# A change to a kernel

A Trainium2 kernel in Tile. Each change is traced through the code before it is run; then its result is given, and at the end why.

## The inputs

From the reference program:

~~~python
kernel_name = 'mk_pixart_seq_d2_seqx_r2_33bc91'
~~~

The reference program's inputs, by name, type and shape:

~~~text
x: float32 [8, 512, 512]
ctx_1024: float32 [8, 77, 512]
cond_1024: float32 [8, 512]
L0_xcond_Wq: float32 [512, 512]
L0_xcond_bq: float32 [512]
L0_xcond_Wkv: float32 [512, 1024]
L0_xcond_bkv: float32 [1024]
L0_xcond_Wp: float32 [512, 512]
L0_xcond_bp: float32 [512]
L0_xcond_Wss_q: float32 [512, 1024]
L0_xcond_bss_q: float32 [1024]
L0_xcond_Wss_kv: float32 [512, 1024]
L0_xcond_bss_kv: float32 [1024]
L1_xcond_W_mod: float32 [512, 3072]
L1_xcond_b_mod: float32 [3072]
L1_xcond_W_qkv: float32 [512, 1536]
L1_xcond_b_qkv: float32 [1536]
L1_xcond_W_proj: float32 [512, 512]
L1_xcond_b_proj: float32 [512]
L1_xcond_W_qc: float32 [512, 512]
L1_xcond_b_qc: float32 [512]
L1_xcond_W_kvc: float32 [512, 1024]
L1_xcond_b_kvc: float32 [1024]
L1_xcond_W_cproj: float32 [512, 512]
L1_xcond_b_cproj: float32 [512]
L1_xcond_W_mlp1: float32 [512, 2048]
L1_xcond_b_mlp1: float32 [2048]
L1_xcond_W_mlp2: float32 [2048, 512]
L1_xcond_b_mlp2: float32 [512]
~~~

## The kernel

This version passes the check below. Parts that the changes do not touch are left out, as marked.

~~~python
from collections import deque
from contextlib import ExitStack
from itertools import islice
import concourse.bass as bass
import concourse.tile as tile
from concourse import mybir
from concourse.bass import ts
from concourse.masks import make_identity
from concourse._compat import with_exitstack
F32 = mybir.dt.float32
I32 = mybir.dt.int32
AF = mybir.ActivationFunctionType
ALU = mybir.AluOpType
AX = mybir.AxisListType
PSUM = bass.MemoryType.PSUM
ENG = mybir.EngineType
P = 128
H = 512
KC = H // P
NH = 16
HD = H // NH
SCALE = HD ** -0.5
RSQRT_SEED = float(0x5F3759DF)
class Filler:
    def __init__(self):
        self.q = deque()
        self.done = set()
        self.credit = 0.0
        self.left = 0
        self.rate = 0.0
    def add(self, key, gen, n=4):
        self.q.append((key, gen))
        self.left += n
    def pace(self, slots):
        self.rate = self.left / slots
    def step(self):
        while self.q:
            key, gen = self.q[0]
            try:
                next(gen)
                self.left -= 1
                return True
            except StopIteration:
                self.done.add(key)
                self.q.popleft()
        return False
    def pump(self):
        self.credit += self.rate
        while self.credit >= 1.0:
            self.credit -= 1.0
            if not self.step():
                self.credit = 0.0
                return
    def need(self, key):
        while key not in self.done:
            assert self.q, key
            if not self.step():
                break
        assert key in self.done, key
    def drain(self):
        while self.step():
            pass
@with_exitstack
def tile_pixart_block(ctx: ExitStack, tc: tile.TileContext, a: dict, out: bass.AP):
    nc = tc.nc
    x, ctx_in, cond = a["x"], a["ctx_1024"], a["cond_1024"]
    B, N, _ = x.shape
    S = ctx_in.shape[1]
    NT = N // P
    MLP = a["L1_xcond_W_mlp1"].shape[1]
    MC = MLP // P
    const = ctx.enter_context(tc.tile_pool(name="const", bufs=1))
    xpool = ctx.enter_context(tc.tile_pool(name="xres", bufs=3))
    dram = ctx.enter_context(tc.tile_pool(name="dram", bufs=1, space=bass.MemoryType.DRAM))
    wpool = ctx.enter_context(tc.tile_pool(name="weights", bufs=5))
    rowp = ctx.enter_context(tc.tile_pool(name="rows", bufs=2))
    small = ctx.enter_context(tc.tile_pool(name="small", bufs=4))
    def load_w(name, u, rows=False, pool=wpool):
# ... lines 79 to 87 left out
    ident = const.tile([P, P], F32, name="ident")
    make_identity(nc, ident)
    pick = const.tile([P, NT, HD // NT, NT], F32, name="pick")
    nc.vector.memset(pick, 0.0)
    for t in range(NT):
# ... lines 93 to 105 left out
    mod_l1 = const.tile([P, 24, B], F32, name="mod_l1")
# ... lines 107 to 109 left out
    def bias_cols(name, n=1, at=0):
        c = col_at[name] + at
        return bcol[:, c : c + n]
    def mod_unit(wname, bname, u, dst, psp, tag, gate=None, plus_one=False):
        w = load_w(wname, u)
        ps = psp.tile([P, H], F32, tag=tag, name=f"mod_ps_{wname}_{u}")
        if gate is not None:
# ... lines 117 to 125 left out
        for j in range(KC):
            for k in range(KC):
                nc.tensor.matmul(
                    ps[:, j * B : (j + 1) * B], lhsT=w[:, k, ts(j, P)], rhs=csT[:, k, :],
# ... lines 130 to 132 left out
        nc.vector.tensor_tensor(
            d,
            ps[:, : KC * B].rearrange("p (j b) -> p j b", b=B),
            bias_cols(bname, KC, KC * u).unsqueeze(2).to_broadcast([P, KC, B]),
# ... lines 137 to 140 left out
    def mod_pair(wname, bname, dst, pool, psp):
        for u in range(2):
# ... lines 143 to 150 left out
            nc.scalar.copy(m, ps[:B, :])
            pt = psp.tile([P, H], F32, tag="ps", name=f"modT_ps_{wname}_{u}")
            for j in range(KC):
                nc.tensor.transpose(pt[:, ts(j, B)], m[:, ts(j, P)], ident[:B, :B])
            bias = bias_cols(bname, KC, KC * u)
            if u == 0:
                nc.vector.tensor_scalar(bias, bias, 1.0, None, ALU.add)
            nc.vector.tensor_tensor(
                dst[:, ts(u, KC), :],
                pt[:, : KC * B].rearrange("p (j b) -> p j b", b=B),
                bias.unsqueeze(2).to_broadcast([P, KC, B]),
                ALU.add,
            )
    R = B * S
    CT = -(-R // P)
    RL = R - (CT - 1) * P
    def load_context(pool):
        cx = pool.tile([P, CT, H], F32, tag="cx", bufs=1, name="cx")
        rows = ctx_in.rearrange("b s h -> (b s) h")
        nc.scalar.dma_start(
            out=cx[:, : CT - 1, :],
            in_=rows[: (CT - 1) * P, :].rearrange("(t p) h -> p t h", p=P),
        )
        nc.scalar.dma_start(out=cx[:RL, CT - 1, :], in_=rows[(CT - 1) * P :, :])
        return cx
    x_src = {
        "x": [x[b] for b in range(B)],
        "a": [dram.tile([N, H], F32, name=f"xa_{b}") for b in range(B)],
        "c": [dram.tile([N, H], F32, name=f"xc_{b}") for b in range(B)],
# ... lines 180 to 186 stand in the diff
            ph, b = x_order[len(x_sb)]
            t = xpool.tile([P, NT, H], F32, tag="x", name=f"x_{ph}{b}")
            nc.scalar.dma_start(out=t, in_=x_src[ph][b].rearrange("(t p) d -> p t d", p=P))
            x_sb[ph, b] = t
    kv_x = tc.alloc_tile_pool(name="kv_x", bufs=1)
    sp = tc.alloc_tile_pool(name="setup", bufs=1)
    with tc.tile_pool(name="setup_ps", bufs=2, space=PSUM) as spp:
        c_sb = sp.tile([B, H], F32, name="c_sb")
        nc.scalar.dma_start(out=c_sb, in_=cond)
        cx = load_context(sp)
        brow = sp.tile([n_cols, P], F32, name="brow")
        for name, n in col_names:
            at = col_at[name]
            nc.scalar.dma_start(
# ... lines 201 to 206 left out
        nc.tensor.transpose(bp[:, :n_cols], brow, ident[:n_cols, :n_cols])
        nc.vector.tensor_copy(bcol, bp[:, :n_cols])
        for name in ("L0_xcond_bq", "L1_xcond_b_qkv", "L1_xcond_b_qc"):
            nc.vector.tensor_scalar(
                bias_cols(name, KC), bias_cols(name, KC), SCALE, None, ALU.mult
            )
        cp = spp.tile([P, H], F32, tag="ps", name="csT_ps")
        for k in range(KC):
            nc.tensor.transpose(cp[:, ts(k, B)], cs[:, ts(k, P)], ident[:B, :B])
# ... lines 216 to 219 left out
        next_x()
        w_l0 += [load_w("L0_xcond_Wq", 0), load_w("L0_xcond_Wp", 0)]
    def ln_stats(tiles, rows, eps, nm):
        return run(ln_stats_pieces(tiles, rows, eps, nm))
    def ln_stats_pieces(tiles, rows, eps, nm):
        n = len(tiles)
        mv = small.tile([P, NT, 2], F32, tag="mv", name=f"mv_{nm}")
        for i, t in enumerate(tiles):
            st = small.tile([P, 6], F32, tag="st", name=f"st_{nm}_{i}")
            nc.vector.bn_stats(st[:rows], t)
            nc.vector.bn_aggr(mv[:rows, i, :], st[:rows])
            if i % 2:
                yield
        return mv, rsqrt(mv[:rows, :n, 1], eps, nm, n)
    def rsqrt(var, eps, nm, n):
        rows = var.shape[0]
        v = small.tile([P, CT], F32, tag="ln_v", name=f"lnv_{nm}")
        y = small.tile([P, CT], F32, tag="ln_y", name=f"lny_{nm}")
        t = small.tile([P, CT], F32, tag="ln_t", name=f"lnt_{nm}")
        v, y, t = v[:rows, :n], y[:rows, :n], t[:rows, :n]
        nc.vector.tensor_scalar(v, var, eps, None, ALU.add)
        nc.vector.tensor_scalar(
            y.bitcast(I32), v.bitcast(I32), -0.5, RSQRT_SEED, ALU.mult, ALU.add
        )
        nc.vector.tensor_scalar(v, v, -0.5, None, ALU.mult)
        for _ in range(3):
            nc.vector.tensor_tensor(t, y, y, ALU.mult)
            nc.vector.tensor_tensor(t, t, v, ALU.mult)
            nc.vector.scalar_tensor_tensor(y, t, 1.5, y, ALU.add, ALU.mult)
        return y
    def normalise(dst, src, mv, y, i, rows):
        nc.vector.tensor_scalar(
            dst, src, mv[:rows, i, 0:1], y[:rows, i : i + 1], ALU.subtract, ALU.mult
        )
    def ln_T(b, eps, nm, pool, psp, res, scale=None, shift=None, bufs=5, tag="t", fine=False):
        xb = x_sb[nm, b]
        pieces = ln_stats_pieces([xb[:, t, :] for t in range(NT)], P, eps, f"{nm}{b}")
        if fine:
            mv, y = yield from pieces
            yield
        else:
            mv, y = run(pieces)
        xh = pool.tile([P, NT, H], F32, tag="xh", bufs=1, name=f"xh_{nm}{b}")
        for t in range(NT):
            normalise(xh[:, t, :], xb[:, t, :], mv, y, t, P)
            if fine and t % 2:
                yield
        for k in range(KC):
            pt = psp.tile([P, H], F32, tag=tag, name=f"lnT_ps_{nm}{b}_{k}")
            for t in range(NT):
                nc.tensor.transpose(pt[:, ts(t, P)], xh[:, t, ts(k, P)], ident)
            o = pool.tile([P, N], F32, tag="xnT", bufs=bufs, name=f"xnT_{nm}{b}_{k}")
            if scale is None:
                nc.scalar.copy(o, pt)
            else:
                nc.scalar.activation(
                    o, pt, AF.Identity, bias=shift[:, k, b : b + 1], scale=scale[:, k, b : b + 1]
                )
            res.append(o)
            yield
    def mm_T(ps, w, j, xT):
        for k in range(KC):
            nc.tensor.matmul(
                ps, lhsT=w[:, k, ts(j, P)], rhs=xT[k], start=(k == 0), stop=(k == KC - 1)
            )
            yield
    def mm_N(ps, w, xT, cols):
        for k in range(KC):
            nc.tensor.matmul(
                ps, lhsT=xT[k][:, cols], rhs=w[:, k, :], start=(k == 0), stop=(k == KC - 1)
            )
            yield
    def run(gen):
        while True:
            try:
                next(gen)
            except StopIteration as stop:
                return stop.value
    def add_residual(b, t, ps, b_row, gate, pool, nm):
        tmp = pool.tile([P, H], F32, tag="res", bufs=2, name=f"res_{nm}{b}_{t}")
        nc.vector.tensor_tensor(tmp, ps, b_row, ALU.add)
        xt = x_sb[nm, b][:, t, :]
        if gate is not None:
            nc.gpsimd.tensor_tensor(tmp, tmp, gate, ALU.mult)
        nc.gpsimd.tensor_tensor(xt, xt, tmp, ALU.add)
        nc.sync.dma_start(out=x_dst[nm][b][ts(t, P), :], in_=xt)
    def gate_rows(gate, b, pool, nm, bufs=2):
# ... lines 307 to 310 left out
        wide = pool.tile([P, KC, P], F32, tag="res", bufs=2, name=f"wide_{name}")
# ... lines 312 to 318 left out
    def normalise_m(b):
        xb = [x_sb["m", 0][:, t, :] for t in range(NT)]
        mv, y = run(ln_stats_pieces(xb, P, 1e-6, f"m{b}"))
        for t in range(NT):
            normalise(xb[t], xb[t], mv, y, t, P)
    with tc.tile_pool(name="ps_s", bufs=2, space=PSUM) as ps_s:
        def cross_phase(nm, eps, w, names, modulated, work, prep, cx, stack, between=None, ending=None):
            w_k, w_v, w_q, w_o = w
            bq, bkv, bo_row = names
            HB = R // 2
            kT = work.tile([P, KC, R], F32, tag="ckT", bufs=1, name=f"ckT_{nm}")
            vs = work.tile([S, B, H], F32, tag="cv", bufs=1, name=f"cv_{nm}")
            cT = prep.tile([P, KC, R], F32, tag="cT", bufs=1, name=f"cT_{nm}")
            mv = small.tile([P, CT, 2], F32, tag="cmv", bufs=1, name=f"cmv_{nm}")
# ... lines 333 to 335 left out
                bn = small.tile([P, 6], F32, tag="st", name=f"cst_{nm}_{t}")
# ... lines 337 to 341 left out
            for k in range(KC):
                pt = ps_s.tile([P, 2, H], F32, tag="s", name=f"cT_ps_{nm}{k}")
                pt = pt.rearrange("p r h -> p (r h)")
# ... lines 345 to 360 left out
            for t, n in enumerate(parts):
                pv = ps_m.tile([P, H], F32, tag="m", name=f"cv_ps_{nm}{t}")
# ... lines 363 to 371 left out
            for j in range(KC):
                for g in range(2):
                    pk = ps_m.tile([P, H], F32, tag="m", name=f"ckT_ps_{nm}{j}_{g}")
# ... lines 375 to 383 left out
            work = stack.enter_context(tc.tile_pool(name=f"work_{nm}", bufs=2))
            fill = Filler()
            st = [dict(xT=[], q={}, o=[]) for _ in range(B)]
            def queries(b, fc):
                pq = ps_m.tile([P, H], F32, tag="m", name=f"q_ps_{nm}{b}_{fc}")
                yield from mm_T(pq, w_q, fc, st[b]["xT"])
                qT = work.tile([P, N], F32, tag="qT", bufs=2, name=f"qT_{nm}{b}_{fc}")
                nc.scalar.activation(
                    qT, pq, AF.Identity, bias=bias_cols(bq, 1, fc), scale=SCALE
                )
                st[b]["q"][fc] = qT
            def project(b, t):
                pr = ps_m.tile([P, H], F32, tag="m", name=f"proj_ps_{nm}{b}_{t}")
                yield from mm_N(pr, w_o, st[b]["o"], ts(t, P))
                add_residual(b, t, pr, bo_row, None, work, nm)
                if t == NT - 1 and between is not None:
                    between(b)
            def scores(b, fc):
                nmf = f"{nm}{b}_{fc}"
                qT = st[b]["q"].pop(fc)
                sc = [ps_s.tile([P, 2, H], F32, tag="s", name=f"s_{nmf}_{i}") for i in range(2)]
                for t in range(NT):
                    for h in range(4):
                        nc.tensor.matmul(
                            sc[h // 2][:, h % 2, ts(t, S)],
                            lhsT=qT[ts(h, HD), ts(t, P)], rhs=kT[ts(h, HD), fc, ts(b, S)],
# ... lines 410 to 412 left out
                for i in range(2):
                    sv = sc[i][:, :, : NT * S].rearrange("p r (t s) -> p r t s", s=S)
                    mx = small.tile([P, 2, NT], F32, tag="mx", name=f"mx_{nmf}_{i}")
                    nc.vector.tensor_reduce(mx, sv, AX.X, ALU.max)
                    p = work.tile([P, 2, NT, S], F32, tag="p", bufs=4, name=f"p_{nmf}_{i}")
                    nc.vector.tensor_tensor(
                        p, sv, mx.unsqueeze(3).to_broadcast([P, 2, NT, S]), ALU.subtract
                    )
                    nc.scalar.activation(p, p, AF.Exp)
                    sm = small.tile([P, 2, NT], F32, tag="sums", name=f"sm_{nmf}_{i}")
                    nc.vector.tensor_reduce(sm, p, AX.X, ALU.add)
                    nc.vector.reciprocal(sm, sm)
                    nc.vector.tensor_tensor(
                        p, p, sm.unsqueeze(3).to_broadcast([P, 2, NT, S]), ALU.mult
                    )
                    ps.append(p)
                return ps
            def outputs(b, fc, ps):
                nmf = f"{nm}{b}_{fc}"
                pTs = []
                for h in range(4):
                    if h % 2 == 0:
                        pTs.append(
                            work.tile([S, 2, H], F32, tag="pT", bufs=2, name=f"pT_{nmf}_{h}")
                        )
                    pp = ps_m.tile([P, H], F32, tag="t", name=f"pT_ps_{nmf}_{h}")
                    for t in range(NT):
                        nc.tensor.transpose(pp[:S, ts(t, P)], ps[h // 2][:, h % 2, t, :], ident)
                    nc.scalar.copy(pTs[-1][:, h % 2, :], pp[:S, :])
                    fill.pump()
                po = ps_m.tile([P, H], F32, tag="m", name=f"o_ps_{nmf}")
                for h in range(4):
                    nc.tensor.matmul(
                        po[ts(h, HD), :],
                        lhsT=vs[:, b, fc * P + h * HD : fc * P + (h + 1) * HD],
                        rhs=pTs[h // 2][:, h % 2, :],
                        start=True, stop=True,
                    )
                o = work.tile([P, H], F32, tag="oT", bufs=7, name=f"oT_{nmf}")
                nc.vector.tensor_scalar(o, po, bias_cols(bkv, 1, KC + fc), None, ALU.add)
                st[b]["o"].append(o)
            def prelude(b):
                if modulated:
                    return ln_T(
                        b, eps, nm, work, ps_m, st[b]["xT"], mod_q[:, 0:KC, :], mod_q[:, KC:, :]
                    )
                return ln_T(b, eps, nm, work, ps_m, st[b]["xT"])
            units = [(b, fc) for b in range(B) for fc in range(KC)]
            run(prelude(0))
            run(queries(0, 0))
            fill.done.add(("q", 0, 0))
            before, ln = None, {}
            for n, (b, fc) in enumerate(units):
                if fc == 0:
                    next_x()
                fill.need(("q", b, fc))
                now = (b, fc, scores(b, fc))
                if n + 1 < len(units):
                    fill.add(("q", *units[n + 1]), queries(*units[n + 1]))
                if b > 0:
                    fill.add(("o", b - 1, fc), project(b - 1, fc))
                if fc in (1, 2) and b + 1 < B:
                    ln[b + 1] = ln.get(b + 1) or prelude(b + 1)
                    fill.add(("ln", b + 1, fc), islice(ln[b + 1], KC // 2), 2)
                fill.rate = 1.0
                if before is not None:
                    outputs(*before)
                fill.drain()
                before = now
            fill.drain()
            if ending is not None:
                ending()
            outputs(*before)
            for t in range(NT):
# ... lines 487 to 547 stand in the diff
                    nc.tensor.transpose(
                        pt[: 4 * NT, :P], self.nmx.rearrange("p h t -> p (h t)"), ident
                    )
# ... lines 551 to 588 stand in the diff
                        self.po = ps_o.tile([P, H], F32, tag="o", name=f"o_ps_{self.nm}")
                    vt = st[self.b]["v"][k]
                    for h in range(4):
                        nc.tensor.matmul(
                            self.po[ts(h, HD), :],
                            lhsT=vt[:, self.fc * P + h * HD : self.fc * P + (h + 1) * HD],
                            rhs=self.e[k][h // 2][:, h % 2, :],
                            start=(k == 0), stop=(k == NT - 1),
                        )
                def sums(self):
                    pz = ps_m.tile([P, H], F32, tag="m", name=f"z_ps_{self.nm}")
                    for t in range(NT):
                        for h in range(4):
                            nc.tensor.matmul(
                                pz[ts(h, HD), :P],
                                lhsT=pick[:, t].rearrange("p r t -> p (r t)"),
                                rhs=self.acc[h // 2][:, h % 2, ts(t, P)],
                                start=(t == 0), stop=(t == NT - 1),
                            )
# ... lines 608 to 616 stand in the diff
                            out=self.rb[ts(h, HD), :],
                            in_=d[h, :NT, :].rearrange("t q -> (t q)").partition_broadcast(HD),
                        )
                def finish(self):
# ... lines 621 to 689 stand in the diff
                dict(plus_one=False), dict(plus_one=True), dict(gate=gate_m),
            ]
            if b < len(args):
                mod_unit("L1_xcond_W_mod", "L1_xcond_b_mod", b, mod_l1, ps_m, "m", **args[b])
        with ExitStack() as stack:
            ps_m = stack.enter_context(tc.tile_pool(name="ps_x", bufs=2, space=PSUM))
            stack.enter_context(tc.manual_schedule(engines={ENG.PE}))
            bo = load_row("L0_xcond_bp", 0, "bo")
            names = ("L0_xcond_bq", "L0_xcond_bkv", bo)
# ... lines 699 to 707 stand in the diff
        with tc.tile_pool(name="kv_c", bufs=1) as kv, ExitStack() as stack:
            ps_m = stack.enter_context(tc.tile_pool(name="ps_c", bufs=2, space=PSUM))
            stack.enter_context(tc.manual_schedule(engines={ENG.PE}))
            w_c = [load_w("L1_xcond_W_kvc", 0), load_w("L1_xcond_W_kvc", 1),
                   load_w("L1_xcond_W_qc", 0), load_w("L1_xcond_W_cproj", 0)]
            bo = load_row("L1_xcond_b_cproj", 0, "bo")
            names = ("L1_xcond_b_qc", "L1_xcond_b_kvc", bo)
            prep = tc.alloc_tile_pool(name="prep_c", bufs=1)
            cx = load_context(prep)
            cross_phase(
                "c", 1e-6, w_c, names, False, kv, prep, cx, stack, ending=lambda: normalise_m(0)
            )
        w_m1 = {u: load_w("L1_xcond_W_mlp1", u) for u in (0, 2, 1, 3)}
    w_m2 = [load_w("L1_xcond_W_mlp2", 0, rows=True)]
    bo_row = load_row("L1_xcond_b_mlp2", 0, "bo")
    with tc.tile_pool(name="mlp", bufs=1) as mlp, tc.tile_pool(
        name="mlp_w", bufs=MC // KC - 1
    ) as mlp_w, tc.tile_pool(
        name="ps_q", bufs=6, space=PSUM
    ) as ps_q, tc.tile_pool(
        name="ps_t", bufs=2, space=PSUM
    ) as ps_t, tc.manual_schedule(engines=None):
# ... lines 730 to 732 left out
        FH, N2, H2 = MC // 2, N // 2, H // 2
        mod_scale, mod_shift = mod_l1[:, 4 * KC : 5 * KC, :], mod_l1[:, 3 * KC : 4 * KC, :]
        hT = mlp.tile([P, MC, N], F32, name="hT")
        a1, a2, a4 = [mlp.tile([P, 2, FH * P], F32, name=f"w1_s{i}") for i in (1, 2, 4)]
        t1, t2, t4 = [mlp.tile([P, FH, H2], F32, name=f"w2_t{i}") for i in (1, 2, 4)]
        xT = xpool.tile([P, KC, N], F32, tag="x", name="xT_m")
        h1 = xpool.tile([P, FH, N2], F32, tag="x", name="h_s1")
        h2 = mlp.tile([P, FH, N2], F32, name="h_s2")
        x_cur = x_sb["m", 0]
        xc = x_cur.rearrange("p t (k n) -> p t k n", k=2)
        add, sub = ALU.add, ALU.subtract
        def w1(half, k, j):
            return w_m1[half * 2 + j // KC][:, 2 * k : 2 * k + 2, ts(j % KC, P)]
        def w2(half, c, j):
            return w_m2[half * 2 + j // KC][:, j % KC, ts(c, H2)]
        def sums_w1(j):
            at = (slice(None), slice(None), ts(j, P))
            nc.vector.tensor_tensor(a1[at], w1(1, 0, j), w1(1, 1, j), add)
            nc.vector.tensor_tensor(a2[at], a1[at], w1(0, 0, j), sub)
            nc.vector.tensor_tensor(a4[at], w1(0, 1, j), a2[at], sub)
# ... lines 753 to 758 left out
        def load_x(b):
            nc.sync.dma_start(out=x_cur, in_=x_src["m"][b].rearrange("(t p) d -> p t d", p=P))
        def transpose_x(b, k):
            pt = ps_t.tile([P, H], F32, tag="t", name=f"lnT_ps_m{b}_{k}")
            for t in range(NT):
                nc.tensor.transpose(pt[:, ts(t, P)], x_cur[:, t, ts(k, P)], ident)
            nc.scalar.activation(
                xT[:, k, :], pt, AF.Identity,
                bias=mod_shift[:, k, b : b + 1], scale=mod_scale[:, k, b : b + 1],
            )
        def sums_x():
            x11, x12 = xT[:, 0:2, :N2], xT[:, 0:2, N2:]
            x21, x22 = xT[:, 2:4, :N2], xT[:, 2:4, N2:]
            nc.vector.tensor_tensor(xc[:, 0], x12, x11, sub)
            nc.vector.tensor_tensor(xc[:, 1], x22, xc[:, 0], sub)
            nc.vector.tensor_tensor(xc[:, 3], x21, xc[:, 1], sub)
            nc.vector.tensor_tensor(xc[:, 2], x22, x12, sub)
        class Quad:
            BANKS = {1: (0, 0), 6: (0, 1), 5: (1, 0), 7: (1, 1), 2: (2, 0), 4: (2, 1), 3: (3, 0)}
            def __init__(self, nm):
                self.nm = nm
                self.banks = {}
            def product(self, i, pairs):
                n, half = self.BANKS[i]
                if n not in self.banks:
                    self.banks[n] = ps_q.tile(
                        [P, 2, N2], F32, tag="q", name=f"q_ps_{self.nm}_{n}"
                    )
                for k, (lhsT, rhs) in enumerate(pairs):
                    nc.tensor.matmul(
                        self.banks[n][:, half], lhsT=lhsT, rhs=rhs,
                        start=(k == 0), stop=(k == len(pairs) - 1),
                    )
            def add(self, dst, i, src):
                n, half = self.BANKS[i]
                nc.vector.tensor_tensor(dst, self.banks[n][:, half], src, add)
# ... lines 795 to 815 left out
        def hidden(b):
            rows = lambda w, at=None: [w[:, k] if at is None else w[:, k, at] for k in range(2)]
            first, second = slice(0, N2), slice(N2, N)
# ... lines 819 to 849 left out
        def outputs(b, after):
# ... lines 851 to 854 left out
            pieces = {}
            def load_piece(n):
                t, r, c = order[n]
                xr = mlp.tile([P, H2], F32, tag="xr", bufs=4, name=f"xr_{b}_{n}")
                nc.sync.dma_start(out=xr, in_=x_src["m"][b][ts(t + 2 * r, P), ts(c, H2)])
                pieces[t, r, c] = xr
            def result(t, r, c, make):
                n = order.index((t, r, c))
                dst = mlp.tile([P, H2], F32, tag="res", bufs=3, name=f"res_m{b}_{n}")
                bias = bo_row[:, ts(c, H2)]
                make(dst)
                nc.vector.tensor_tensor(dst, dst, bias, add)
                xr = pieces.pop((t, r, c))
# ... lines 868 to 950 left out
~~~

## The check

Each version is built for the chip and then run in the instruction-level simulator with its race detector on. The run must end, and the outputs must be finite and agree with the reference within bounds. A version can fail by a data race, a semaphore race, a deadlock, NaN or inf, wrong values, a read of memory that it has not written, or a refusal by the build. The simulator fills memory that was never written with NaN and refuses most reads of bytes that still belong to an earlier tile. Tile gives a tile its slot at its first write; tiles of one tag take their slots in the order in which the code first writes them, while other ready work may be reordered; a deadlock over slots is found when the kernel is built.

## Change 1, to the kernel above

~~~diff
--- before.py
+++ after.py
@@ -180,7 +180,7 @@
         "m": [dram.tile([N, H], F32, name=f"xm_{b}") for b in range(B)],
     }
     x_dst = {"x": x_src["a"], "a": x_src["c"], "c": x_src["m"], "m": [out[b] for b in range(B)]}
-    x_order = [(ph, b) for ph in "xacm" for b in range(B)]
+    x_order = [(ph, b) for ph in "xacm" for b in range(B if ph in "xc" else 1)]
     x_sb = {}
     def next_x():
         if len(x_sb) < len(x_order):
@@ -487,61 +487,130 @@
                 run(project(B - 1, t))
         def self_phase(w, bo_row, work):
             w_q, w_k, w_v, w_o = w
-            fill = Filler()
-            st = [dict(xT=[], v=[], o=[], qk={}) for _ in range(B)]
+            st = [dict(xT=[], v={}, o=[], q={}, k={}, x={}) for _ in range(B)]
             bias = "L1_xcond_b_qkv"
-            def prelude(b):
-                return ln_T(
-                    b, 1e-6, "a", work, ps_m, st[b]["xT"],
-                    mod_l1[:, KC : 2 * KC, :], mod_l1[:, 0:KC, :], tag="m", fine=True,
+            x_cur = x_sb["a", 0]
+            mbs = [xpool.tile([P, 4, N], F32, tag="x", name=f"mb_a{i}") for i in range(2)]
+            later = []
+            def flush():
+                while later:
+                    later.pop(0)()
+            def load_x(b):
+                nc.scalar.dma_start(
+                    out=x_cur, in_=x_src["a"][b].rearrange("(t p) d -> p t d", p=P)
                 )
+            def load_tile(b, t):
+                xr = work.tile([P, H], F32, tag="xr", bufs=2, name=f"xr_a{b}_{t}")
+                nc.scalar.dma_start(out=xr, in_=x_src["a"][b][ts(t, P), :])
+                st[b]["x"][t] = xr
+            def ln_pieces(b):
+                xb = [x_cur[:, t, :] for t in range(NT)]
+                mv, y = yield from ln_stats_pieces(xb, P, 1e-6, f"a{b}")
+                yield
+                for t in range(NT):
+                    normalise(xb[t], xb[t], mv, y, t, P)
+                    if t % 2:
+                        yield
+            def transpose_x(b, k):
+                pt = ps_m.tile([P, H], F32, tag="m", name=f"lnT_ps_a{b}_{k}")
+                for t in range(NT):
+                    nc.tensor.transpose(pt[:, ts(t, P)], x_cur[:, t, ts(k, P)], ident)
+                o = work.tile([P, N], F32, tag="xnT", bufs=5, name=f"xnT_a{b}_{k}")
+                nc.scalar.activation(
+                    o, pt, AF.Identity,
+                    bias=mod_l1[:, k, b : b + 1], scale=mod_l1[:, KC + k, b : b + 1],
+                )
+                st[b]["xT"].append(o)
             def values(b, t):
                 pv = ps_m.tile([P, H], F32, tag="m", name=f"v_ps_{b}_{t}")
-                yield from mm_N(pv, w_v, st[b]["xT"], ts(t, P))
-                vt = work.tile([P, H], F32, tag="v", bufs=8, name=f"v_{b}_{t}")
-                nc.scalar.copy(vt, pv)
-                st[b]["v"].append(vt)
-            def queries_keys(b, fc):
+                for i, _ in enumerate(mm_N(pv, w_v, st[b]["xT"], ts(t, P))):
+                    if i == KC - 1:
+                        vt = work.tile([P, H], F32, tag="v", bufs=6, name=f"v_{b}_{t}")
+                        nc.scalar.copy(vt, pv)
+                        st[b]["v"][t] = vt
+                    yield
+            def queries(b, fc):
                 pq = ps_m.tile([P, H], F32, tag="m", name=f"q_ps_a{b}_{fc}")
-                yield from mm_T(pq, w_q, fc, st[b]["xT"])
-                qT = work.tile([P, N], F32, tag="qT", bufs=4, name=f"qT_a{b}_{fc}")
-                nc.scalar.activation(qT, pq, AF.Identity, bias=bias_cols(bias, 1, fc), scale=SCALE)
+                for i, _ in enumerate(mm_T(pq, w_q, fc, st[b]["xT"])):
+                    if i == KC - 1:
+                        qT = work.tile([P, N], F32, tag="qT", name=f"qT_a{b}_{fc}")
+                        nc.scalar.activation(
+                            qT, pq, AF.Identity, bias=bias_cols(bias, 1, fc), scale=SCALE
+                        )
+                        st[b]["q"][fc] = qT
+                    yield
+            def keys(b, fc):
                 pk = ps_m.tile([P, H], F32, tag="m", name=f"k_ps_a{b}_{fc}")
-                yield from mm_T(pk, w_k, fc, st[b]["xT"])
-                kT = work.tile([P, N], F32, tag="kT", bufs=4, name=f"kT_a{b}_{fc}")
-                nc.scalar.activation(kT, pk, AF.Identity, bias=bias_cols(bias, 1, KC + fc))
-                st[b]["qk"][fc] = (qT, kT)
+                for i, _ in enumerate(mm_T(pk, w_k, fc, st[b]["xT"])):
+                    if i == KC - 1:
+                        kT = work.tile([P, N], F32, tag="kT", name=f"kT_a{b}_{fc}")
+                        nc.scalar.activation(
+                            kT, pk, AF.Identity, bias=bias_cols(bias, 1, KC + fc)
+                        )
+                        st[b]["k"][fc] = kT
+                    yield
             def project(b, t):
                 if t == 0:
                     st[b]["g"] = gate_rows(gate_a, b, work, "a")
                 pr = ps_m.tile([P, H], F32, tag="m", name=f"proj_ps_a{b}_{t}")
-                yield from mm_N(pr, w_o, st[b]["o"], ts(t, P))
-                add_residual(b, t, pr, bo_row, st[b]["g"], work, "a")
+                for i, _ in enumerate(mm_N(pr, w_o, st[b]["o"], ts(t, P))):
+                    if i == KC - 1:
+                        xr = st[b]["x"].pop(t)
+                        tmp = work.tile([P, H], F32, tag="res", bufs=2, name=f"res_a{b}_{t}")
+                        nc.vector.tensor_tensor(tmp, pr, bo_row, ALU.add)
+                        nc.gpsimd.tensor_tensor(tmp, tmp, st[b]["g"], ALU.mult)
+                        nc.gpsimd.tensor_tensor(xr, xr, tmp, ALU.add)
+                        def store():
+                            nc.sync.dma_start(out=x_dst["a"][b][ts(t, P), :], in_=xr)
+                            if t + 2 < NT:
+                                load_tile(b, t + 2)
+                        later.append(store)
+                    yield
             class Group:
-                def __init__(self, b, fc):
-                    self.b, self.fc, self.nm = b, fc, f"a{b}_{fc}"
+                def __init__(self, n):
+                    self.b, self.fc = divmod(n, KC)
+                    self.nm = f"a{self.b}_{self.fc}"
+                    self.mb = mbs[n % 2]
                     self.e = {}
-                def banks(self, what):
-                    return [
-                        ps_s.tile([P, 2, H], F32, tag="s", name=f"{what}_{self.nm}_{i}")
+                def scores(self, k):
+                    qT, kT = st[self.b]["q"][self.fc], st[self.b]["k"][self.fc]
+                    sc = [
+                        ps_s.tile([P, 2, H], F32, tag="s", name=f"sT{k}_{self.nm}_{i}")
                         for i in range(2)
                     ]
-                def maxima(self, t):
-                    qT, kT = st[self.b]["qk"][self.fc]
-                    if t == 0:
-                        self.nmx = small.tile(
-                            [P, 4, NT], F32, tag="nmx", name=f"nmx_{self.nm}"
-                        )
-                    sc = self.banks(f"s{t}")
                     for h in range(4):
                         nc.tensor.matmul(
                             sc[h // 2][:, h % 2, :],
-                            lhsT=qT[ts(h, HD), ts(t, P)], rhs=kT[ts(h, HD), :],
+                            lhsT=kT[ts(h, HD), ts(k, P)], rhs=qT[ts(h, HD), :],
                             start=True, stop=True,
                         )
+                    self.e[k] = [
+                        work.tile([P, 2, N], F32, tag="e", bufs=12, name=f"e_{self.nm}_{k}_{i}")
+                        for i in range(2)
+                    ]
+                    if k == 1:
+                        self.mx = [
+                            work.tile([P, 2, N], F32, tag="mx", bufs=2, name=f"mx_{self.nm}_{i}")
+                            for i in range(2)
+                        ]
                     for i in range(2):
+                        nc.scalar.copy(self.e[k][i], sc[i])
+                        if k:
+                            nc.vector.tensor_tensor(
+                                self.mx[i], sc[i], self.e[0][i] if k == 1 else self.mx[i], ALU.max
+                            )
+                def maxima(self):
+                    self.nmx = small.tile([P, 4, NT], F32, tag="nmx", name=f"nmx_{self.nm}")
+                    for i in range(2):
+                        pt = ps_s.tile([P, 2, H], F32, tag="s", name=f"mT_{self.nm}_{i}")
+                        for h in range(2):
+                            for t in range(NT):
+                                nc.tensor.transpose(
+                                    pt[:, h, ts(t, P)], self.mx[i][:, h, ts(t, P)], ident
+                                )
                         nc.vector.tensor_reduce(
-                            self.nmx[:, 2 * i : 2 * i + 2, t], sc[i], AX.X, ALU.max, negate=True
+                            self.nmx[:, 2 * i : 2 * i + 2, :],
+                            pt.rearrange("p h (t k) -> p h t k", k=P), AX.X, ALU.max, negate=True,
                         )
                 def spread(self):
                     pt = ps_m.tile([P, H], F32, tag="m", name=f"mxT_ps_{self.nm}")
@@ -551,38 +620,26 @@
                     row = small.tile([4 * NT, P], F32, tag="mxT", bufs=2, name=f"mxT_{self.nm}")
                     nc.scalar.copy(row, pt[: 4 * NT, :P])
                     d = dram.tile([4, N], F32, tag="mx", bufs=4, name=f"mxd_{self.nm}")
-                    nc.sync.dma_start(
-                        out=d.rearrange("h (t q) -> (h t) q", q=P), in_=row
-                    )
-                    self.mb = work.tile([P, 4, N], F32, tag="mb", bufs=2, name=f"mb_{self.nm}")
+                    nc.sync.dma_start(out=d.rearrange("h (t q) -> (h t) q", q=P), in_=row)
                     nc.sync.dma_start(
                         out=self.mb.rearrange("p h n -> p (h n)"),
                         in_=d.rearrange("h n -> (h n)").partition_broadcast(P),
                     )
                 def weights(self, k):
-                    qT, kT = st[self.b]["qk"][self.fc]
-                    sc = self.banks(f"sT{k}")
-                    for h in range(4):
-                        nc.tensor.matmul(
-                            sc[h // 2][:, h % 2, :],
-                            lhsT=kT[ts(h, HD), ts(k, P)], rhs=qT[ts(h, HD), :],
-                            start=True, stop=True,
-                        )
-                    es = []
                     for i in range(2):
-                        e = work.tile([P, 2, N], F32, tag="e", bufs=8, name=f"e_{self.nm}_{k}_{i}")
-                        nc.vector.tensor_tensor(e, sc[i], self.mb[:, 2 * i : 2 * i + 2, :], ALU.add)
+                        e = self.e[k][i]
+                        nc.gpsimd.tensor_tensor(e, e, self.mb[:, 2 * i : 2 * i + 2, :], ALU.add)
                         nc.scalar.activation(e, e, AF.Exp)
-                        es.append(e)
-                    self.e[k] = es
+                def accumulate(self, k):
                     if k == 1:
                         self.acc = [
                             work.tile([P, 2, N], F32, tag="acc", bufs=2, name=f"acc_{self.nm}_{i}")
                             for i in range(2)
                         ]
-                    for i in range(2 if k else 0):
-                        nc.gpsimd.tensor_tensor(
-                            self.acc[i], self.e[0][i] if k == 1 else self.acc[i], es[i], ALU.add
+                    for i in range(2):
+                        nc.vector.tensor_tensor(
+                            self.acc[i], self.e[0][i] if k == 1 else self.acc[i],
+                            self.e[k][i], ALU.add,
                         )
                 def outputs(self, k):
                     if k == 0:
@@ -608,9 +665,7 @@
                     r = small.tile([P, P], F32, tag="rz", bufs=2, name=f"rz_{self.nm}")
                     nc.vector.reciprocal(r, pz[:, :P])
                     d = dram.tile([4, HD, P], F32, tag="rz", bufs=4, name=f"rzd_{self.nm}")
-                    nc.sync.dma_start(
-                        out=d.rearrange("h c q -> (h c) q"), in_=r
-                    )
+                    nc.sync.dma_start(out=d.rearrange("h c q -> (h c) q"), in_=r)
                     self.rb = work.tile([P, N], F32, tag="rb", bufs=2, name=f"rb_{self.nm}")
                     for h in range(4):
                         nc.sync.dma_start(
@@ -621,69 +676,108 @@
                     o = work.tile([P, N], F32, tag="oT", bufs=6, name=f"oT_{self.nm}")
                     nc.vector.tensor_tensor(o, self.po, self.rb, ALU.mult)
                     st[self.b]["o"].append(o)
-            groups = [Group(b, fc) for b in range(B) for fc in range(KC)]
-            def queue(b, fc):
+            def beside(b, fc):
+                more = b + 1 < B
                 if fc == 0:
-                    next_x()
-                    for j in (2, 3):
-                        fill.add(("qk", b, j), queries_keys(b, j), 8)
-                elif b + 1 < B:
-                    if fc == 1:
-                        fill.add(("ln", b + 1), prelude(b + 1), 9)
-                    else:
-                        fill.add(("qk", b + 1, fc - 2), queries_keys(b + 1, fc - 2), 8)
-                if b > 0 and fc in (1, 2):
-                    for t in (range(3) if fc == 1 else (3,)):
-                        fill.add(("o", b - 1, t), project(b - 1, t))
-                if b + 1 < B and fc > 1:
-                    for t in ((0,) if fc == 2 else (1, 2, 3)):
-                        fill.add(("v", b + 1, t), values(b + 1, t))
+                    todo = [values(b, 2), values(b, 3), queries(b, 2), keys(b, 2)]
+                elif fc == 1:
+                    todo = [project(b - 1, t) if b else iter(()) for t in range(2)]
+                    todo += [queries(b, 3), keys(b, 3)]
+                elif fc == 2:
+                    todo = [project(b - 1, t) if b else iter(()) for t in (2, 3)]
+                    todo += [queries(b + 1, 0), keys(b + 1, 0)] if more else []
+                else:
+                    todo = [values(b + 1, 0), values(b + 1, 1)] if more else [iter(())] * 2
+                    todo += [queries(b + 1, 1), keys(b + 1, 1)] if more else []
+                return todo + [iter(())] * (4 - len(todo))
+            def pump(gen, n):
+                for _ in range(n):
+                    next(gen, None)
+            groups = [Group(n) for n in range(B * KC)]
+            first = groups[0]
+            run(ln_pieces(0))
+            for k in range(KC):
+                transpose_x(0, k)
+            load_x(1)
             fold_value_bias(bias, 2 * KC, w_o, bo_row, work, ps_m)
-            run(prelude(0))
-            run(queries_keys(0, 0))
-            for t in range(NT):
-                groups[0].maxima(t)
-                run(values(0, t))
-                fill.done.add(("v", 0, t))
-            groups[0].spread()
-            run(queries_keys(0, 1))
-            fill.done |= {("qk", 0, 0), ("qk", 0, 1)}
-            last = None
+            run(queries(0, 0))
+            run(keys(0, 0))
+            for k, gen in enumerate([values(0, 0), values(0, 1), queries(0, 1), keys(0, 1)]):
+                first.scores(k)
+                run(gen)
+            first.maxima()
+            first.spread()
+            last, ln = None, None
             for n, g in enumerate(groups):
-                queue(g.b, g.fc)
+                b, fc = g.b, g.fc
                 nxt = groups[n + 1] if n + 1 < len(groups) else None
+                f = beside(b, fc)
+                if fc == 0 and b + 1 < B:
+                    ln = ln_pieces(b + 1)
+                pieces = {0: 3, 1: 2}.get(fc, 0) if b + 1 < B else 0
+                if fc == 0:
+                    if b > 0:
+                        load_tile(b - 1, 0)
+                        load_tile(b - 1, 1)
+                    if b + 1 == B:
+                        next_x()
+                if last is not None:
+                    last.accumulate(3)
+                g.weights(0)
                 if nxt is not None:
-                    fill.need(("qk", nxt.b, nxt.fc))
-                fill.pace(8)
-                for step in ("a0", "a1", "b0", "a2", "a3", "b1", "b2", "b3"):
-                    i = int(step[1])
-                    if step[0] == "a":
-                        if nxt is not None:
-                            nxt.maxima(i)
-                    else:
-                        g.weights(i)
-                    if last is not None:
-                        if step in ("a0", "a1"):
-                            last.outputs(NT - 2 + i)
-                        elif step == "b0":
-                            last.sums()
-                        elif step == "b1":
-                            last.finish()
-                    if step == "b1" and nxt is not None:
-                        nxt.spread()
-                    if step in ("b2", "b3"):
-                        if step == "b2":
-                            fill.need(("v", g.b, NT - 1))
-                        g.outputs(i - 2)
-                    fill.pump()
+                    nxt.scores(0)
+                pump(f[0], 4)
+                if nxt is not None:
+                    nxt.scores(1)
+                if last is not None:
+                    last.sums()
+                g.weights(1)
+                if pieces:
+                    next(ln, None)
+                if nxt is not None:
+                    nxt.scores(2)
+                if fc == 2 and b + 1 < B:
+                    transpose_x(b + 1, 0)
+                    transpose_x(b + 1, 1)
+                pump(f[1], 4)
+                flush()
+                if fc == 2 and b + 1 < B:
+                    transpose_x(b + 1, 2)
+                    transpose_x(b + 1, 3)
+                    if b + 2 < B:
+                        load_x(b + 2)
+                g.weights(2)
+                if nxt is not None:
+                    nxt.scores(3)
+                if last is not None:
+                    last.finish()
+                g.outputs(0)
+                g.outputs(1)
+                pump(f[2], 2)
+                g.accumulate(1)
+                if nxt is not None:
+                    nxt.maxima()
+                pump(f[2], 2)
+                pump(f[3], 2)
+                flush()
+                if nxt is not None:
+                    nxt.spread()
+                g.weights(3)
+                g.accumulate(2)
+                for _ in range(pieces - 1):
+                    next(ln, None)
+                pump(f[3], 2)
+                g.outputs(2)
+                g.outputs(3)
                 last = g
-            fill.drain()
-            last.outputs(NT - 2)
-            last.outputs(NT - 1)
+            last.accumulate(3)
             last.sums()
+            load_tile(B - 1, 0)
+            load_tile(B - 1, 1)
             last.finish()
             for t in range(NT):
                 run(project(B - 1, t))
+                flush()
         def later_modulation(b):
             args = [
                 dict(plus_one=False), dict(plus_one=True), dict(gate=gate_a),
@@ -699,9 +793,9 @@
             cross_phase("x", 1e-5, w_l0, names, True, kv_x, sp, cx, stack, later_modulation)
         kv_x.release()
         with tc.tile_pool(name="work_a", bufs=2) as work, tc.tile_pool(
-            name="ps_a", bufs=3, space=PSUM
+            name="ps_a", bufs=2, space=PSUM
         ) as ps_m, tc.tile_pool(
-            name="ps_o", bufs=1, space=PSUM
+            name="ps_o", bufs=2, space=PSUM
         ) as ps_o, tc.manual_schedule(engines=None):
             w_l1 = [load_w("L1_xcond_W_qkv", u) for u in range(3)] + [load_w("L1_xcond_W_proj", 0)]
             self_phase(w_l1, load_row("L1_xcond_b_proj", 0, "bo"), work)
~~~

### Trace

1. Hunks in order.
   - `x_order`: phases "a" and "m" shrink to one tile each (tag "x", 3 slots).
   - `self_phase` head: two `mbs` tiles in tag "x", in-place `x_cur`, new `load_x`, `load_tile` (tag "xr", 2), `ln_pieces`, `transpose_x` (tag "xnT", 5), `values` (tag "v", 8 to 6), split `queries`/`keys` (2 slots each), and `project` with deferred stores.
   - `Group.scores` writes raw scores to tag "e" (8 to 12) and running maxima to "mx" (2). `maxima` transposes these through tag "s".
   - `spread` writes `self.mb`. `weights` works in place with GpSimd and ScalarE. `accumulate` moves to VectorE.
   - The driver becomes `beside`/`pump` in a fixed order.
   - Pools: `ps_a` 3 to 2, `ps_o` 1 to 2.

2. `next_x` count. Setup makes one visible call, then the cross phase makes B calls at `fc == 0`, giving x0..x(B-1) and a0. The self phase now makes one call (`if b + 1 == B`), giving c0. The second cross phase makes B, giving c1..c(B-1) and m0, and `normalise_m` needs m0. Is c0 loaded too early? `project(0, t)` runs at b=1, so B must exceed 2. `rsqrt` slices `[P, CT]` to 4 columns, so R > 384. `ts(t, S)` for four t fits 512 columns, so S <= 128 and B >= 4. `project(0, 3)` therefore precedes the load, and the count closes.

3. Tag "x" slots. At entry a0 holds one slot; mb0 and mb1 take the two slots of finished x tiles. c0 is written at b=B-1, after the last `transpose_x(B-1, 3)`, which ran at b=B-2, fc=2. `load_x(b + 2)` is skipped there, so a0's slot is free and c0 fits.

4. LN generator. `ln_stats_pieces` yields twice, then one yield, then two after the normalise pairs: five in all. `pieces` gives 3 at fc=0 (1 + 2) and 2 at fc=1 (1 + 1), so five steps finish before the fc=2 transposes. `load_x(1)` follows `transpose_x(0, k)`. The residual is reread from `x_src["a"]`, so the in-place normalise harms nothing. Bias column k is the shift and KC + k the scale, matching the removed call.

5. Projection generators. `queries`, `keys` and `values` do their evacuation before the fourth yield, so four `pump` steps complete each. Tiles "xr" 0 and 1 load at fc=0, are stored by the `flush` at fc=1, and `load_tile(b, t + 2)` follows. Two slots suffice, with `x.pop(t)` always after the load. "v": 4 live plus 2 written at fc=3 equals 6, exactly its slots. "xnT": batch b is last read at the end of fc=1 and b+1 is written at fc=2. "oT" peaks at 5 of 6. "qT"/"kT": group n+2 is written after `nxt.scores(3)`, with at most 2 live.

6. PSUM. `ps_s` takes 2 x 2 banks, `ps_a` 2 and `ps_o` 2, eight in all. In tag "m" the worst overlap is the half-done f[3] with `spread`, two tiles, and it fits. ScalarE and VectorE both read `sc[i]`. The PSUM page of the Trainium skill makes even two reads of one bank and quadrant a collision, but both accesses are to one tile and Tile orders a same-bank pair of two engines.

7. Maxima arithmetic. `mx` holds [key, h, query] maxima over the key tiles. The transposes give [query, key], and reducing axis X of `p h t k` gives [P, 2, NT] negated. `spread` lays these out as (h t) q, which matches the query axis of `e`. In `weights` GpSimd touches only `e` and `mb`, both SBUF, so the operands are legal and the values agree.

8. Tag "e", 12 slots. Each group's `scores(k)` first writes two tiles, `nc.scalar.copy(self.e[k][i], sc[i])`. The prologue runs `first.scores(k)` for k=0..3, so 8 slots are held.
   Trip n=0, with `last` None:
   - `g.weights(0)` is in place, 8 held.
   - `nxt.scores(0)` makes 10.
   - `nxt.scores(1)` makes 12.
   - `g.weights(1)` is in place and releases nothing.
   - `nxt.scores(2)` wants slots 13 and 14.

   Question: has any `e` of `g` had its last reader? `e[0]` is read by `g.outputs(0)` (PE) and `g.accumulate(1)` (VectorE). `e[1]` is read by `g.outputs(1)` and `g.accumulate(1)`. `e[2]` and `e[3]` are read later still. All of these stand after `nxt.scores(3)` in the code, so none is free at `scores(2)`.

9. Can the later readers run first? The phase is under `tc.manual_schedule(engines=None)`, while the cross phases name `{ENG.PE}`. The natural reading of None is every engine in code order, and the exact counts of step 5 fit that. Then:
   - ScalarE stands at the copy of `sT2` into `e`, waiting for a slot.
   - That slot needs `g.outputs(0)` on PE.
   - PE must first issue `nxt.scores(3)`, whose two "s" tiles need both slots held by the `sT2` tiles. Those tiles are released only after the waiting copies.
   - VectorE's `accumulate(1)` also stands behind the maxima of `scores(2)` and `scores(3)`.

   The chain closes: copy, `outputs(0)`, `scores(3)`, "s" slot, copy. PE order alone is enough to close it, without any order on ScalarE or VectorE. Only a scheduler free to lift PE's `outputs(0)` above `scores(3)` would escape.

10. Steady state. At a middle trip, `last.accumulate(3)` frees the two remaining tiles of `last`, leaving 8, and the same climb to 14 recurs. At the last trip `nxt` is None and nothing is asked for. The shortage thus exists from n=0, at four tiles over (16 wanted at `scores(3)`).

11. Space. "e" grows 16 KiB, "mx" adds 8 and "xr" adds 4. Removing "mb" saves 16 KiB and "xh" 8, "v" saves 4, and "qT" and "kT" save 8 together. The pool shrinks, so no refusal for space follows.

12. Weighing. Residual, LN, maxima and PSUM checks close. The remaining fault is tag "e": 12 slots for 14 and then 16 live tiles, with the releasing matmuls placed behind the blocked ones on PE. It is met in the first trip and independent of timing, provided the manual schedule covers PE. The forecast is a slot deadlock, found when the kernel is built; the residual doubt is the meaning of `engines=None`.

Verdict before the run: it deadlocks (chance of passing: 12 in 100).

### Result

The version deadlocked.

~~~text
DeadlockException: Deadlock detected!
Tile w_L1_xcond_W_kvc_1_9979 (needed by I-9980, InstDMACopy from kernel.py::82) is waiting for a slot of tag 'w' of pool 'weights' (bufs=5); all of that tag's slots are held by w_L1_xcond_W_kvc_0_9977, w_L1_xcond_W_proj_0_3750, w_L1_xcond_W_qkv_0_3744, w_L1_xcond_W_qkv_1_3746, w_L1_xcond_W_qkv_2_3748.
Tile row_L1_xcond_b_mlp2_0_13426 (needed by I-13427, InstDMACopy from kernel.py::86) is waiting for a slot of tag 'bo' of pool 'rows' (bufs=2); all of that tag's slots are held by row_L1_xcond_b_cproj_0_9985, row_L1_xcond_b_proj_0_3752.
Tile e_a0_1_2_0_3995 (needed by I-3997, InstTensorCopy from kernel.py::597) is waiting for a slot of tag 'e' of pool 'work_a' (bufs=12); all of that tag's slots are held by e_a0_0_0_0_3845, e_a0_0_0_1_3846, e_a0_0_1_0_3862, e_a0_0_1_1_3863, e_a0_0_2_0_3883, e_a0_0_2_1_3884, e_a0_0_3_0_3902, e_a0_0_3_1_3903, e_a0_1_0_0_3953, e_a0_1_0_1_3954, e_a0_1_1_0_3970, e_a0_1_1_1_3971.
Tile sT3_a0_1_0_4012 (needed by I-4014, InstMatmult from kernel.py::582) is waiting for a slot of tag 's' of pool 'ps_s' (bufs=2); all of that tag's slots are held by sT2_a0_1_0_3989, sT2_a0_1_1_3990.
If the tiles on a line above must be live at the same time, raise bufs= for their tag or give some of them another tag.
  line 1041, in kernel: with _tile.TileContext(nc) as tc:
~~~

## Trying a fix

Steps 8 and 9 found it: `e_a0_1_2_0` from `nxt.scores(2)` waits for one of 12 'e' slots, `sT3_a0_1_0` behind it. Releasing `e[0]` and `e[1]` earlier supplies four slots; `bufs=16` would cost 16 KiB more. The 'w' and 'bo' waits are downstream.

~~~diff
--- before.py
+++ after.py
@@ -733,4 +733,7 @@
                     last.sums()
                 g.weights(1)
+                g.accumulate(1)
+                g.outputs(0)
+                g.outputs(1)
                 if pieces:
                     next(ln, None)
@@ -752,8 +755,5 @@
                 if last is not None:
                     last.finish()
-                g.outputs(0)
-                g.outputs(1)
                 pump(f[2], 2)
-                g.accumulate(1)
                 if nxt is not None:
                     nxt.maxima()
~~~

After `nxt.scores(1)` 12 'e' tiles live; the moved readers release four, so `scores(2)` and `scores(3)` climb from 8 back to 12. The next trip's `last.accumulate(3)` leaves 8 again. `g.po` now overlaps `last.po` until `last.finish()`, two tiles for the two `ps_o` slots, and `last.sums()` still frees both 'acc' slots first. The residual risk is a later fault in lines that the first deadlock hid. Chance of passing: 85 in 100.

The patched version passed the check.

The run confirms that releasing the first two pairs before `nxt.scores(2)` is enough at 12 slots; it was not run on a chip. The patch cures the fault and keeps the stored scores. It gives up an overlap: PE now meets `g.outputs(0)` and `g.outputs(1)`, which wait on `AF.Exp`, before `nxt.scores(2)`.

## Why change 1 failed

The message gives the rule: a tile waits until a slot of its tag is free, so under a fixed order no last reader may stand behind an instruction that waits, directly or through others, for the write that needs its slot. Before the change `maxima` kept only `self.nmx`, and `weights` made a group's `e` tiles in that group's own trip. Storing the next group's scores a trip early removed that protection.

On a chip. The build stops while the instructions are being ordered, so no program exists and nothing reaches a chip.

The trace in hindsight. Step 8's count decided it, and the second half of step 9 accounts for the wait on tag 's'. The slot totals of step 5 and the space sum of step 11 hold on a recount.

Step 9 rested on a reading of `engines=None`; the result agrees that the releasing `g.outputs(0)` was not lifted over `nxt.scores(3)`. Step 2 counted only the `next_x` calls that are printed. The patched version passed, so no second fault showed.

To carry over. When a change writes tiles of a tag earlier or keeps them longer under a fixed engine order, count the live tiles at each new write. Where the count exceeds the slots, find the last readers of the oldest tile. If one of them stands on its engine behind an instruction that depends on the waiting write, through data or through a slot of another tag, and the same holds for the other tiles that hold the tag's slots, the slots deadlock; issue that reader ahead of that instruction or give the tag enough slots.
